# A change to a kernel

A Trainium2 kernel in Tile for eight cores. Each change is traced through the code before it is run; then its result is given, and at the end why.

## The inputs

From the reference program:

~~~python
kernel_name = 'mk_seq_preln_d1_jaxref_r4_c3c013'
~~~

The reference program's inputs, by name, type and shape, before any split over the cores:

~~~text
L0_attn_x: bfloat16 [4, 2048, 512]
L0_attn_time_maa_k: bfloat16 [1, 1, 512]
L0_attn_time_maa_v: bfloat16 [1, 1, 512]
L0_attn_time_maa_r: bfloat16 [1, 1, 512]
L0_attn_time_maa_g: bfloat16 [1, 1, 512]
L0_attn_time_decay: bfloat16 [32, 1]
L0_attn_time_faaaa: bfloat16 [32, 1]
L0_attn_Wr: bfloat16 [512, 512]
L0_attn_Wk: bfloat16 [512, 512]
L0_attn_Wv: bfloat16 [512, 512]
L0_attn_Wg: bfloat16 [512, 512]
L0_attn_Wo: bfloat16 [512, 512]
L0_attn_gamma: bfloat16 [512]
L0_attn_beta: bfloat16 [512]
L0_ffn_W0: bfloat16 [2048, 512]
L0_ffn_bias0: bfloat16 [2048]
L0_ffn_W1: bfloat16 [512, 2048]
L0_ffn_bias1: bfloat16 [512]
~~~

## The kernel

This version passes the check below.

~~~python
from concourse import mybir, bass
BF = mybir.dt.bfloat16
F32 = mybir.dt.float32
I32 = mybir.dt.int32
ALU = mybir.AluOpType
ACT = mybir.ActivationFunctionType
AX = mybir.AxisListType
P = 128
C = 512
NB = 4
NT = 8
H = 32
NF = 16
EPS_LN = 1e-5
EPS_GN = 1e-5 * 144
def input_shard_spec():
    return {}
def kernel(tc, ins, outs):
    nc = tc.nc
    ins = {k: v[tuple(slice(None) for _ in v.shape)] for k, v in ins.items()}
    outs = [o[tuple(slice(None) for _ in o.shape)] for o in outs]
    out = outs[0]
    V, S, G, PE = nc.vector, nc.scalar, nc.gpsimd, nc.tensor
    from contextlib import ExitStack
    with ExitStack() as es:
        sb = es.enter_context(tc.sbuf_pool(name="sb", bufs=1))
        wk = es.enter_context(tc.sbuf_pool(name="wk", bufs=2))
        ps = es.enter_context(tc.psum_pool(name="ps", bufs=1))
        dr = es.enter_context(tc.tile_pool(name="dr", bufs=1, space=bass.MemoryType.DRAM))
        es.enter_context(tc.manual_schedule(engines={mybir.EngineType.Pool}))
        es_early = ExitStack()
        ea = es_early.enter_context(tc.sbuf_pool(name="ea", bufs=1))
        tpb = ps.tile([P, 512], F32, name="tpb")
        half = [0]
        def pmm(name, tag="mm", dt=F32):
            if tag == "tp":
                half[0] ^= 1
                t = tpb[:, 256 * half[0]:256 * half[0] + 256]
                return t if dt == F32 else t.bitcast(dt)
            n = 512 * (1 if dt == F32 else 2)
            return ps.tile([P, n], dt, name=name, tag=tag, bufs={"mm": 3, "sc": 2, "y": 2}[tag])
        def x4(name):
            return ea.tile([P, NB, 512], BF, name=name, tag="x4", bufs=4)
        pid_s = nc.sync.partition_id()
        xf = ins["L0_attn_x"].flatten_outer_dims()
        x = sb.tile([P, NT, C], BF, name="x")
        xh = ea.tile([1, C], BF, name="xh")
        for q in range(4):
            src = xf[bass.ds(pid_s * 1024 + q * 256, 256), :].rearrange("(t p) c -> p t c", p=P)
            nc.sync.dma_start(x[:, 2 * q:2 * q + 2, :], src)
            if q == 0:
                nc.sync.dma_start(xh[:], xf[bass.ds((pid_s * 1024 + 8191) % 8192, 1), :])
        def wT_load(pool, name, nb_out, nb_in):
            t = pool.tile([P, nb_in, nb_out * P], BF, name="wT_" + name)
            nc.sync.dma_start_transpose(t[:], ins[name])
            return t
        td = ins["L0_attn_time_decay"].flatten()
        tdm = ea.tile([8, NB], BF, name="tdm")
        nc.gpsimd.dma_start(tdm[:], td.rearrange("(b h) -> h b", h=8))
        tdu = ea.tile([P, 2, H], BF, name="tdu")
        nc.gpsimd.dma_start(tdu[:, 0, :], td.partition_broadcast(P))
        nc.gpsimd.dma_start(tdu[:, 1, :], ins["L0_attn_time_faaaa"].flatten().partition_broadcast(P))
        vr = ea.tile([16, P], BF, name="vr")
        vr2 = ea.tile([24, P], BF, name="vr2")
        for i, n in enumerate(["time_maa_k", "time_maa_v", "time_maa_r", "time_maa_g"]):
            nc.scalar.dma_start(vr[4 * i:4 * i + 4, :], ins["L0_attn_" + n].flatten().rearrange("(b p) -> b p", p=P))
        wv_nat = x4("wv_nat")
        nc.scalar.dma_start(wv_nat[:], ins["L0_attn_Wv"].rearrange("(o p) c -> p o c", p=P))
        wkT = wT_load(ea, "L0_attn_Wk", 4, 4)
        wrT = wT_load(ea, "L0_attn_Wr", 4, 4)
        wgT = wT_load(ea, "L0_attn_Wg", 4, 4)
        woT = wT_load(sb, "L0_attn_Wo", 4, 4)
        w0T = wT_load(sb, "L0_ffn_W0", NF, 4)
        w1T = wT_load(sb, "L0_ffn_W1", 4, NF)
        first = ExitStack()
        first.enter_context(tc.manual_schedule(engines={mybir.EngineType.PE, mybir.EngineType.Activation, mybir.EngineType.DVE}))
        warm = sb.tile([P, 256], BF, name="warm")
        V.memset(warm[:], 0.5)
        ident = sb.tile([P, P], BF, name="ident")
        V.memset(ident[:], 1.0)
        blk = sb.tile([P, 8, 16], BF, name="blk")
        V.memset(blk[:], 1.0)
        sel = ea.tile([8, P], BF, name="sel")
        V.memset(sel[:], 1.0)
        It = ea.tile([P, 64], BF, name="It")
        V.memset(It[:], 1.0)
        alt = ea.tile([P, 4, 2], F32, name="alt")
        V.memset(alt[:, :, 0:1], 0.0)
        V.memset(alt[:, :, 1:2], 1.0)
        G.affine_select(out=ident[:], in_=ident[:], pattern=[[1, P]], compare_op=ALU.is_equal, fill=0.0, base=0, channel_multiplier=-1)
        G.affine_select(out=blk[:], in_=blk[:], pattern=[[-16, 8], [0, 16]], compare_op=ALU.is_ge, fill=0.0, base=0, channel_multiplier=1)
        G.affine_select(out=blk[:], in_=blk[:], pattern=[[16, 8], [0, 16]], compare_op=ALU.is_ge, fill=0.0, base=15, channel_multiplier=-1)
        G.affine_select(out=sel[:], in_=sel[:], pattern=[[1, P]], compare_op=ALU.is_ge, fill=0.0, base=0, channel_multiplier=-16)
        G.affine_select(out=sel[:], in_=sel[:], pattern=[[-1, P]], compare_op=ALU.is_ge, fill=0.0, base=15, channel_multiplier=16)
        pid_v = nc.vector.partition_id()
        hm = sb.tile([P, 1], F32, name="hm")
        V.tensor_copy(hm[:], alt[:].rearrange("p a b -> p (a b)")[:, bass.ds(pid_v, 1)])
        hmb = ea.tile([1, 1], BF, name="hmb")
        V.tensor_copy(hmb[:], hm[0:1, :])
        cen = ea.tile([P, P], BF, name="cen")
        V.scalar_tensor_tensor(cen[:], blk[:].rearrange("p a b -> p (a b)"), -1.0 / 16, ident[:], ALU.mult, ALU.add)
        par = sb.tile([P, 2], F32, name="par")
        V.tensor_reduce(par[:], blk[:, :, 0:1].rearrange("p (g two) o -> p two (g o)", two=2), AX.X, ALU.add)
        e63 = ea.tile([P, 1], F32, name="e63")
        c64 = ea.tile([P, 17], F32, name="c64")
        ci = ea.tile([P, 64], F32, name="ci")
        Et = ea.tile([P, 64], F32, name="Et")
        for q in range(2):
            r = slice(64 * q, 64 * q + 64)
            G.iota(e63[r, :], [[0, 1]], base=63, channel_multiplier=-1, allow_small_or_imprecise_dtypes=True)
            G.iota(Et[r, :], [[1, 64]], base=-1, channel_multiplier=-1, allow_small_or_imprecise_dtypes=True)
            G.affine_select(out=It[r, :], in_=It[r, :], pattern=[[1, 64]], compare_op=ALU.is_equal, fill=0.0, base=0, channel_multiplier=-1)
        for q in range(2):
            r = slice(64 * q, 64 * q + 64)
            G.affine_select(out=Et[r, :], in_=Et[r, :], pattern=[[1, 64]], compare_op=ALU.is_gt, fill=1e34, base=0, channel_multiplier=-1)
        G.iota(c64[:], [[64, 17]], base=0, channel_multiplier=0, allow_small_or_imprecise_dtypes=True)
        G.iota(ci[:], [[1, 64]], base=0, channel_multiplier=0, allow_small_or_imprecise_dtypes=True)
        v = sb.tile([P, NT, C], BF, name="v")
        nc.gpsimd.dma_start(vr2[0:4, :], ins["L0_attn_gamma"].rearrange("(b p) -> b p", p=P))
        nc.gpsimd.dma_start(vr2[4:8, :], ins["L0_attn_beta"].rearrange("(b p) -> b p", p=P))
        nc.gpsimd.dma_start(vr2[8:24, :], ins["L0_ffn_bias0"].rearrange("(b p) -> b p", p=P))
        b1bc = sb.tile([P, C], BF, name="b1bc")
        nc.gpsimd.dma_start(b1bc[:], ins["L0_ffn_bias1"].partition_broadcast(P))
        def rsqrt_steps(o, var, n, scale, eps, tag):
            v = wk.tile([P, n], F32, name="rs_v" + tag, bufs=2)
            b = wk.tile([P, n], F32, name="rs_b" + tag, bufs=2)
            y = wk.tile([P, n], F32, name="rs_y" + tag, bufs=2)
            y2 = wk.tile([P, n], F32, name="rs_z" + tag, bufs=2)
            yield V.tensor_scalar(v[:], var, 0.5 * scale, 0.5 * eps, ALU.mult, ALU.add)
            yield V.tensor_scalar(y[:].bitcast(I32), v[:].bitcast(I32), -0.5, 1597463007.0 - 4194304.0, ALU.mult, ALU.add)
            for src, dst in ((y[:], y2[:]), (y2[:], o)):
                if n == 1:
                    yield V.tensor_scalar(b[:], src, src, v[:], ALU.mult, ALU.mult)
                    yield V.tensor_scalar(dst, b[:], 1.5, src, ALU.subtract, ALU.mult)
                else:
                    yield V.tensor_tensor(b[:], src, src, ALU.mult)
                    yield V.tensor_tensor(b[:], b[:], v[:], ALU.mult)
                    yield V.scalar_tensor_tensor(dst, b[:], 1.5, src, ALU.subtract, ALU.mult)
        def weave(steps, work):
            work = list(work)
            for _ in steps:
                if work:
                    work.pop(0)()
            for fn in work:
                fn()
        lwrow = ea.tile([P, H], F32, name="lwrow")
        lwP = ea.tile([P, NB], F32, name="lwP")
        kwt = ea.tile([P, H, 16], BF, name="kwt")
        w64 = sb.tile([P, 17, NB], F32, name="w64")
        rwt = sb.tile([P, NB, 64], BF, name="rwt")
        vec = sb.tile([P, 40], F32, name="vec")
        def w64_table():
            for b in range(NB):
                S.activation(w64[:, :, b], c64[:], ACT.Exp, scale=lwP[:, b:b + 1])
        def rw_table():
            for b in range(NB):
                S.activation(rwt[:, b, :], ci[:], ACT.Exp, scale=lwP[:, b:b + 1])
        def late_vectors():
            vt2 = pmm("vt2", "tp", BF)
            PE.transpose(vt2[:, 0:24], vr2[:], ident[0:24, 0:24])
            V.tensor_copy(vec[:, 16:40], vt2[:, 0:24])
        def maa(i, b):
            return vec[:, 4 * i + b:4 * i + b + 1]
        wvT = ea.tile([P, NB, C], BF, name="wvT")
        def wv_centre(b):
            t = pmm("wvp")
            for o in range(4):
                PE.matmul(t[:, o * P:(o + 1) * P], wv_nat[:, o, b * P:(b + 1) * P], cen[:], start=True, stop=True)
            S.copy(wvT[:, b, :], t[:])
        O = 8
        xT = ea.tile([P, NB, 1024 + O], BF, name="xT")
        dT = ea.tile([P, NB, 1024], BF, name="dT")
        mv = ea.tile([P, NT + 1, 2], F32, name="mv")
        rst = ea.tile([P, NT + 1], F32, name="rst")
        V.memset(mv[:, 0, :], 1.0)
        xnh = ea.tile([1, C], BF, name="xnh")
        kT = sb.tile([P, NB, 1024], BF, name="kT")
        Sall = ea.tile([P, 17, NB, 32], F32, name="Sall")
        V.memset(Sall[:, 0], 0.0)
        D = sb.tile([P, 4, 8, 64], BF, name="D")
        xkvs, kvs = {}, {}
        dparts = {}
        def decay_a(g):
            lwg = lwrow[:].rearrange("p (b g q) -> p g b q", b=4, g=4, q=2)[:, g]
            da = wk.tile([P, 4, 2, 64], F32, name="da", tag="f2k", bufs=2)
            Eb = Et[:].unsqueeze(1).unsqueeze(1).to_broadcast([P, 4, 2, 64])
            G.tensor_tensor(da[:], lwg.unsqueeze(3).to_broadcast([P, 4, 2, 64]), Eb, ALU.mult)
            dparts["a", g] = da
        def decay_b(g):
            S.activation(D[:, g], dparts["a", g][:].rearrange("p b q i -> p (b q) i"), ACT.Exp)
        def decay_u(g):
            ug = tdu[:, 1, :].rearrange("p (b g q) -> p g b q", b=4, g=4, q=2)[:, g]
            Ib = It[:].unsqueeze(1).unsqueeze(1).to_broadcast([P, 4, 2, 64])
            ud = ea.tile([P, 4, 2, 64], BF, name="ud", bufs=3)
            G.tensor_tensor(ud[:], ug.unsqueeze(3).to_broadcast([P, 4, 2, 64]), Ib, ALU.mult)
            dparts[g] = ud
        def decay_table(g):
            V.tensor_tensor(D[:, g], D[:, g], dparts[g][:].rearrange("p b q i -> p (b q) i"), ALU.add)
        def stats(i):
            st = wk.tile([P, 6], F32, name="st", bufs=4)
            V.bn_stats(st[:], x[:, i, :])
            V.bn_aggr(mv[:, 1 + i, :], st[:])
        def halo_stats():
            sth = ea.tile([1, 6], F32, name="sth")
            V.bn_stats(sth[:], xh[:])
            V.bn_aggr(mv[0:1, 0, :], sth[:])
        def inv_std(q0, q1):
            c0 = 2 * q0 + (1 if q0 else 0)
            c1 = 2 * q1 + 3
            return rsqrt_steps(rst[:, c0:c1], mv[:, c0:c1, 1], c1 - c0, 1.0, EPS_LN, "lhmn"[q0])
        tps = {}
        def ln_apply(i):
            xi = ea.tile([P, C], BF, name="xn", bufs=3)
            V.tensor_scalar(xi[:], x[:, i, :], mv[:, 1 + i, 0:1], rst[:, 1 + i:2 + i], ALU.subtract, ALU.mult)
            tps[i] = xi
        def ln_transpose(q):
            tps["t", q] = tp = pmm("xtp", "mm", BF)
            for j, i in enumerate((2 * q, 2 * q + 1)):
                for b in range(NB):
                    PE.transpose(tp[:, b * 256 + j * P:b * 256 + (j + 1) * P], tps[i][:, b * P:(b + 1) * P], ident[:])
        def ln_copy(q):
            S.copy(xT[:, :, O + q * 256:O + (q + 1) * 256], tps["t", q][:].rearrange("p (b t) -> p b t", b=NB))
        def shift_diff(q, E):
            lo, hi = q * 256, (q + 1) * 256
            E.tensor_tensor(dT[:, :, lo:hi], xT[:, :, O + lo - 1:O + hi - 1], xT[:, :, O + lo:O + hi], ALU.subtract)
        def mix_alloc(q):
            xkv = x4("xkv")
            xkvs[q] = xkv[:, :, 0:256], xkv[:, :, 256:512]
        def k_mix(q):
            lo, hi = q * 256, (q + 1) * 256
            xk = xkvs[q][0]
            return ([lambda b=b: V.tensor_scalar(xk[:, b, :], dT[:, b, lo:hi], maa(0, b), None, ALU.mult) for b in range(NB)]
                    + [lambda: V.tensor_tensor(xk, xk, xT[:, :, O + lo:O + hi], ALU.add)])
        def v_mix(q):
            lo, hi = q * 256, (q + 1) * 256
            for b in range(NB):
                S.activation(xkvs[q][1][:, b, :], dT[:, b, lo:hi], ACT.Copy, scale=maa(1, b))
        def v_add(q):
            lo, hi = q * 256, (q + 1) * 256
            xv = xkvs[q][1]
            G.tensor_tensor(xv, xv, xT[:, :, O + lo:O + hi], ALU.add)
        def k_proj(q, m):
            lo, hi = q * 256, (q + 1) * 256
            t = pmm("kp")
            for mm in range(2):
                for b in range(NB):
                    PE.matmul(t[:, mm * 256:mm * 256 + 256], wkT[:, b, (m + mm) * P:(m + mm + 1) * P], xkvs[q][0][:, b, :], start=(b == 0), stop=(b == NB - 1))
            S.copy(kT[:, m:m + 2, lo:hi], t[:].rearrange("p (m t) -> p m t", m=2))
        def v_proj(q, j):
            i = 2 * q + j
            t = pmm("vp", "sc")
            for b in range(NB):
                PE.matmul(t[:], xkvs[q][1][:, b, j * P:(j + 1) * P], wvT[:, b, :], start=(b == 0), stop=(b == NB - 1))
            S.copy(v[:, i, :], t[:])
        def kw_transpose(i):
            kvs["t", i] = tk = pmm("tk", "tp", BF)
            for b in range(NB):
                PE.transpose(tk[:, b * P:(b + 1) * P], kT[:, b, i * P:(i + 1) * P], ident[:])
        def kw_scale(i):
            kw = wk.tile([P, C], BF, name="kw", bufs=3)
            V.tensor_tensor(kw[:], kvs["t", i][:, 0:C], kwt[:].rearrange("p h n -> p (h n)"), ALU.mult)
            kvs[i] = kw
        def kv_outer(q):
            kvs["kv", q] = kv = [pmm("kv", "y") for _ in range(2)]
            for j in range(2):
                i = 2 * q + j
                for p in range(16):
                    b, g = p // 4, p % 4
                    for h in range(2):
                        r = slice(64 * h, 64 * h + 64)
                        PE.matmul(kv[h][32 * g:32 * g + 32, j * 128 + b * 32:j * 128 + b * 32 + 32], kvs[i][r, 32 * p:32 * p + 32],
                                  v[r, i, 32 * p:32 * p + 32], start=True, stop=True, tile_position=(64 * h, 32 * g))
        def state_steps(q):
            for j in range(2):
                for h in range(2):
                    c = 4 * q + 2 * j + h
                    yield V.tensor_tensor(Sall[:, c + 1], Sall[:, c], w64[:, 1, :].unsqueeze(2).to_broadcast([P, NB, 32]), ALU.mult)
                    yield V.tensor_tensor(Sall[:, c + 1], Sall[:, c + 1], kvs["kv", q][h][:, j * 128:(j + 1) * 128].rearrange("p (b c) -> p b c", b=4), ALU.add)
        rT = sb.tile([P, NB, 1024], BF, name="rT")
        gT = sb.tile([P, NB, 1024], BF, name="gT")
        rg = {}
        def r_mix(hf):
            lo, hi = hf * 512, (hf + 1) * 512
            rg[0, hf] = xr = x4("xr")
            add = G.tensor_tensor
            if hf == 0:
                mul = [lambda b=b: V.tensor_scalar(xr[:, b, :], dT[:, b, lo:hi], maa(2, b), None, ALU.mult) for b in range(NB)]
            else:
                mul = [lambda b=b: S.activation(xr[:, b, :], dT[:, b, lo:hi], ACT.Copy, scale=maa(2, b)) for b in range(NB)]
            return (mul
                    + [lambda: add(xr[:], xr[:], xT[:, :, O + lo:O + hi], ALU.add)])
        def g_mix(hf):
            lo, hi = hf * 512, (hf + 1) * 512
            rg[1, hf] = xg = x4("xg")
            if hf == 0:
                mul = [lambda b=b: V.tensor_scalar(xg[:, b, :], dT[:, b, lo:hi], maa(3, b), None, ALU.mult) for b in range(NB)]
            else:
                mul = [lambda b=b: S.activation(xg[:, b, :], dT[:, b, lo:hi], ACT.Copy, scale=maa(3, b)) for b in range(NB)]
            return (mul + [lambda: (G if hf else V).tensor_tensor(xg[:], xg[:], xT[:, :, O + lo:O + hi], ALU.add)])
        def run(fns):
            for fn in fns:
                fn()
        def rg_proj(k, hf, m):
            w = wgT if k else wrT
            rg["t", k, hf, m] = t = pmm("rgp")
            for b in range(NB):
                PE.matmul(t[:], w[:, b, m * P:(m + 1) * P], rg[k, hf][:, b, :], start=(b == 0), stop=(b == NB - 1))
        def rg_copy(k, hf, m):
            lo, hi = hf * 512, (hf + 1) * 512
            if k:
                S.activation(gT[:, m, lo:hi], rg["t", k, hf, m][:], ACT.Silu)
            else:
                S.copy(rT[:, m, lo:hi], rg["t", k, hf, m][:])
        wps = pmm("wps", "y")
        def warm_up(n):
            for _ in range(n):
                PE.matmul(wps[:, 0:256], warm[:, 0:P], warm[:], start=True, stop=True)
        warm_up(26)
        S.activation(lwrow[:], tdu[:, 0, :], ACT.Exp)
        lp = pmm("lp", "tp")
        PE.matmul(lp[:, 0:NB], sel[:], tdm[:], start=True, stop=True)
        S.activation(lwP[:], lp[:, 0:NB], ACT.Exp)
        stats(0)
        stats(1)
        halo_stats()
        weave(inv_std(0, 0), [lambda: V.tensor_scalar(lwrow[:], lwrow[:], 1e4, 1e-30, ALU.min, ALU.max),
                              lambda: V.tensor_scalar(lwrow[:], lwrow[:], -1.0, None, ALU.mult),
                              lambda: V.tensor_scalar(lwP[:], lwP[:], 1e4, -1.0, ALU.min, ALU.mult)])
        decay_a(0)
        decay_a(1)
        for b in range(3):
            wv_centre(b)
        S.activation(kwt[:], lwrow[:].unsqueeze(2).to_broadcast([P, H, 16]), ACT.Exp, scale=e63[:])
        ln_apply(0)
        ln_apply(1)
        V.tensor_scalar(xnh[:], xh[:], mv[0:1, 0, 0:1], rst[0:1, 0:1], ALU.subtract, ALU.mult)
        ln_transpose(0)
        hp = pmm("hp", "tp")
        for b in range(NB):
            PE.matmul(hp[:, b:b + 1], xnh[0:1, b * P:(b + 1) * P], hmb[0:1, 0:1], start=True, stop=True)
        ln_copy(0)
        wv_centre(3)
        vt = pmm("vt", "tp", BF)
        PE.transpose(vt[:, 0:16], vr[:], ident[0:16, 0:16])
        warm_up(28)
        decay_b(0)
        decay_b(1)
        decay_u(0)
        decay_u(1)
        decay_a(2)
        decay_a(3)
        stats(2)
        stats(3)
        V.tensor_copy(xT[:, :, O - 1:O], hp[:, 0:NB].unsqueeze(2))
        V.tensor_copy(vec[:, 0:16], vt[:, 0:16])
        mix_alloc(0)
        weave(inv_std(1, 1), [lambda: shift_diff(0, V)] + k_mix(0))
        v_mix(0)
        v_add(0)
        decay_u(2)
        ln_apply(2)
        ln_apply(3)
        k_proj(0, 0)
        ln_transpose(1)
        ln_copy(1)
        k_proj(0, 2)
        stats(4)
        stats(5)
        mix_alloc(1)
        weave(inv_std(2, 2), [lambda: shift_diff(1, V)] + k_mix(1))
        v_mix(1)
        v_add(1)
        v_proj(0, 0)
        v_proj(0, 1)
        ln_apply(4)
        ln_apply(5)
        stats(6)
        stats(7)
        kw_transpose(0)
        kw_transpose(1)
        kw_scale(0)
        kw_scale(1)
        w64_table()
        k_proj(1, 0)
        ln_transpose(2)
        ln_copy(2)
        k_proj(1, 2)
        mix_alloc(2)
        weave(inv_std(3, 3), [lambda: shift_diff(2, V)] + k_mix(2))
        v_mix(2)
        v_add(2)
        v_proj(1, 0)
        v_proj(1, 1)
        kw_transpose(2)
        kw_transpose(3)
        kv_outer(0)
        weave(state_steps(0), [lambda: ln_apply(6), lambda: ln_apply(7), lambda: kw_scale(2), lambda: kw_scale(3), lambda: decay_table(0)])
        decay_u(3)
        k_proj(2, 0)
        ln_transpose(3)
        ln_copy(3)
        k_proj(2, 2)
        mix_alloc(3)
        run([lambda: shift_diff(3, V)] + k_mix(3))
        v_mix(3)
        v_add(3)
        kv_outer(1)
        v_proj(2, 0)
        v_proj(2, 1)
        decay_b(2)
        decay_b(3)
        kw_transpose(4)
        kw_transpose(5)
        xr0 = r_mix(0)
        weave(state_steps(1), xr0[:2] + [lambda: kw_scale(4), lambda: kw_scale(5)] + xr0[2:])
        k_proj(3, 0)
        k_proj(3, 2)
        kv_outer(2)
        rw_table()
        weave(state_steps(2), [lambda g=g: decay_table(g) for g in (1, 2, 3)])
        v_proj(3, 0)
        v_proj(3, 1)
        kw_transpose(6)
        kw_transpose(7)
        kw_scale(6)
        kw_scale(7)
        rg_proj(0, 0, 0)
        rg_copy(0, 0, 0)
        kv_outer(3)
        xg0 = g_mix(0)
        xg1 = g_mix(1)
        weave(state_steps(3), xg0)
        xg1[0]()
        for m in (1, 2, 3):
            rg_proj(0, 0, m)
            rg_copy(0, 0, m)
            xg1[m]()
        Sx = ea.tile([P, 9, NB * 32], BF, name="Sx")
        Sme = ea.tile([P, NB * 32], BF, name="Sme")
        V.tensor_copy(Sme[:], Sall[:, 16].rearrange("p b c -> p (b c)"))
        V.memset(Sx[:, 0], 0.0)
        late_vectors()
        with tc.collective(replica_groups=[list(range(8))], shared_outs=[Sx[:]], sems=1) as cc:
            n = cc.remote_dma_broadcast_einops(Sx[:, 1:9, :], Sme[:], remote_sem=cc.sems[0], repeat="R p f -> S p R f")
            cc.wait_inc(cc.sems[0], n, acquire=[Sx[:]])
        Sin = ea.tile([P, NB, 32], F32, name="Sin")
        sc3 = sb.tile([P, 16, NB, 32], BF, name="sc3")
        sc2s = {}
        def take_state():
            marks["Sin"] = name_of(V.tensor_scalar(Sin[:].rearrange("p b c -> p (b c)"), Sx[:].rearrange("p r f -> p (r f)")[:, bass.ds(pid_v * 128, 128)], hm[:], None, ALU.mult))
        def states_a(c, E):
            sc2s[c] = sc2 = wk.tile([P, 4, NB, 32], F32, name="sc2", tag="f2k", bufs=2)
            E.tensor_tensor(sc2[:], w64[:, c:c + 4, :].unsqueeze(3).to_broadcast([P, 4, NB, 32]),
                            Sin[:].unsqueeze(1).to_broadcast([P, 4, NB, 32]), ALU.mult)
        def states_b(c, E):
            E.tensor_tensor(sc3[:, c:c + 4], sc2s[c][:], Sall[:, c:c + 4], ALU.add)
        smask = blk[:].rearrange("p a b -> p (a b)").rearrange("p (g c) -> p g c", g=4)
        x1s, zTs = {}, {}
        marks = {}
        NOSYNC = mybir.DependencyInfo(mybir.DependencyClass.NoSync, mybir.DependencyReason.DATA)
        def name_of(inst):
            return (inst.ins if hasattr(inst, "ins") else inst).name
        def hold(inst, mark):
            if mark in marks:
                tc.add_manual_dep(inst.ins if hasattr(inst, "ins") else inst, marks[mark], NOSYNC, reason="earlier tiles first")
        def attn(i, t0, when=None):
            ts = slice(i * P, (i + 1) * P)
            L = {}
            rTi = rT[:, :, ts].rearrange("p b (q i) -> p b q i", q=2)
            out = []
            def at(key, t):
                def put(fn):
                    out.append((when[key] if when and key in when else t0 + t, fn))
                    return fn
                return put
            for s in range(2):
                @at(f"rAB{s}", -2.4 + 0.6 * s)
                def _(s=s):
                    if s == 0:
                        L["rAB"] = wk.tile([P, NB, 2, 2, 64], BF, name="rAB", bufs=2)
                    if i == 0 or i >= 3:
                        m = V.tensor_scalar(L["rAB"][:, :, :, s, :], rTi, par[:, s:s + 1], None, ALU.mult)
                    else:
                        m = S.activation(L["rAB"][:, :, :, s, :], rTi, ACT.Copy, scale=par[:, s:s + 1])
                    if i >= 4:
                        hold(m, "x2_2")
            @at("rw", -6.0)
            def _():
                L["rw"] = wk.tile([P, NB, 2, 64], BF, name="rw", bufs=2)
                m = (G if i >= 2 else V).tensor_tensor(L["rw"][:], rTi, rwt[:].unsqueeze(2).to_broadcast([P, NB, 2, 64]), ALU.mult)
            for g in range(4):
                @at(f"sc{g}", 0.5 * g if g < 2 else 0.2 + 0.6 * (g - 1))
                def _(g=g):
                    L["t", g] = t = pmm("scp", "sc")
                    for q in range(2):
                        for b in range(NB):
                            c = 2 * i + q
                            PE.matmul(t[64 * q:64 * q + 64, b * 128:(b + 1) * 128], kT[32 * g:32 * g + 32, b, c * 64:c * 64 + 64],
                                      L["rAB"][32 * g:32 * g + 32, b, q].rearrange("p a i -> p (a i)"), start=True, stop=True,
                                      tile_position=(32 * g, 64 * q))
                @at(f"m{g}", 0.6 + 0.6 * g)
                def _(g=g):
                    L[g] = a = wk.tile([P, NB, 2, 64], BF, name="attm", bufs=5)
                    m = V.tensor_tensor(a[:].rearrange("p b q i -> p (b q) i"), L["t", g][:].rearrange("p (h i) -> p h i", i=64), D[:, g], ALU.mult)
                    if i >= 4:
                        hold(m, "x2_2")
            @at("sbd", -5.5)
            def _():
                L["sbd"] = sbd = wk.tile([P, 2, NB, 4, 32], BF, name="sbd", bufs=2)
                (G if i >= 2 else V).tensor_tensor(sbd[:].rearrange("p q b g c -> p (q b) g c"),
                                sc3[:, 2 * i:2 * i + 2].rearrange("p q b c -> p (q b) c").unsqueeze(2).to_broadcast([P, 8, 4, 32]),
                                smask.unsqueeze(1).to_broadcast([P, 8, 4, 32]), ALU.mult)
            for gs, t in (((0, 1), 3.2), ((2, 3), 3.8)):
                @at(f"av{gs[0]}", t)
                def _(gs=gs):
                    if gs[0] == 0:
                        L["yp"] = pmm("yp", "y")
                    for g in gs:
                        for b in range(NB):
                            for s in range(2):
                                h = 8 * b + 2 * g + s
                                for q in range(2):
                                    r = slice(64 * q, 64 * q + 64)
                                    PE.matmul(L["yp"][r, h * 16:h * 16 + 16], L[g][r, b, s, :], v[r, i, h * 16:h * 16 + 16], start=(h == 0), stop=False,
                                              tile_position=(64 * q, 64 * q), skip_group_check=True)
            @at("inter", 4.4)
            def _():
                for b in range(NB):
                    for q in range(2):
                        PE.matmul(L["yp"][64 * q:64 * q + 64, b * P:(b + 1) * P], L["rw"][:, b, q],
                                  L["sbd"][:, q, b].rearrange("p g c -> p (g c)"), start=False, stop=True, tile_position=(0, 64 * q),
                                  skip_group_check=True)
            @at("ysq", 4.9)
            def _():
                L["ysq"] = wk.tile([P, C], F32, name="ysq", tag="f2k", bufs=2)
                S.activation(L["ysq"][:], L["yp"][:], ACT.Square)
            @at("ysb", 5.4)
            def _():
                L["ysb"] = wk.tile([P, C], BF, name="ysb", bufs=2)
                marks[f"ysb{i}"] = name_of(S.copy(L["ysb"][:], L["yp"][:]))
            @at("vs", 5.6)
            def _():
                L["vs"] = wk.tile([P, H], F32, name="vs", bufs=2)
                L["rs"] = wk.tile([P, H], F32, name="rs", bufs=2)
                V.tensor_reduce(L["vs"][:], L["ysq"][:].rearrange("p (h n) -> p h n", n=16), AX.X, ALU.add)
                L["gn"] = rsqrt_steps(L["rs"][:], L["vs"][:], H, 1.0 / 16, EPS_GN, "g")
            for k in range(8):
                at(f"gn{k}", 6.4 + 0.22 * k)(lambda: next(L["gn"]))
            @at("yn", 8.5)
            def _():
                L["yn"] = yn = wk.tile([P, C], BF, name="yn", bufs=2)
                marks[f"yn{i}"] = name_of(V.tensor_tensor(yn[:].rearrange("p (h n) -> p h n", n=16), L["ysb"][:].rearrange("p (h n) -> p h n", n=16),
                                L["rs"][:].unsqueeze(2).to_broadcast([P, H, 16]), ALU.mult))
            @at("gt", 9.2)
            def _():
                L["ty"] = ty = pmm("ty", "tp", BF)
                for b in range(NB):
                    PE.transpose(ty[:, b * P:(b + 1) * P], L["yn"][:, b * P:(b + 1) * P], ident[:])
            for b in range(NB):
                @at(f"zn{b}", 9.7 + 0.35 * b)
                def _(b=b):
                    if b == 0:
                        L["zn"] = wk.tile([P, NB, P], BF, name="zn", bufs=2)
                    S.activation(L["zn"][:, b, :], L["ty"][:, b * P:(b + 1) * P], ACT.Identity, bias=vec[:, 20 + b:21 + b], scale=vec[:, 16 + b:17 + b])
            @at("z", 11.2)
            def _():
                L["z"] = wk.tile([P, NB, P], BF, name="z", bufs=2)
                V.tensor_tensor(L["z"][:], L["zn"][:], gT[:, :, ts], ALU.mult)
            @at("op", 11.8)
            def _():
                L["o"] = o = pmm("op", "y")
                for b in range(NB):
                    PE.matmul(o[:], L["z"][:, b, :], woT[:, b, :], start=(b == 0), stop=(b == NB - 1))
            @at("x1", 13.0)
            def _():
                L["x1"] = wk.tile([P, C], BF, name="x1", bufs=2)
                V.tensor_tensor(L["x1"][:], L["o"][:], x[:, i, :], ALU.add)
            @at("st", 13.7)
            def _():
                L["st"] = wk.tile([P, 6], F32, name="st2", bufs=2)
                V.bn_stats(L["st"][:], L["x1"][:])
            @at("mv", 14.4)
            def _():
                L["mv"] = wk.tile([P, 2], F32, name="mv2", bufs=2)
                V.bn_aggr(L["mv"][:], L["st"][:])
                L["rs2"] = wk.tile([P, 1], F32, name="rs2", bufs=2)
                L["ln"] = rsqrt_steps(L["rs2"][:], L["mv"][:, 1:2], 1, 1.0, EPS_LN, "2")
            for k in range(6):
                at(f"ln{k}", 14.6 + 0.22 * k)(lambda: next(L["ln"]))
            @at("x1b", 15.5)
            def _():
                x1s[i] = wk.tile([P, C], BF, name="x1b", bufs=5)
                G.tensor_tensor(x1s[i][:], L["x1"][:], b1bc[:], ALU.add)
            @at("x2", 16.7)
            def _():
                L["x2"] = wk.tile([P, C], BF, name="x2", bufs=2)
                marks[f"x2_{i}"] = name_of(V.tensor_scalar(L["x2"][:], L["x1"][:], L["mv"][:, 0:1], L["rs2"][:], ALU.subtract, ALU.mult))
            @at("tz", 17.2)
            def _():
                zTs[i] = wk.tile([P, NB, P], BF, name="zT", bufs=3)
                L["tz"] = tz = pmm("tz", "tp", BF)
                for b in range(NB):
                    PE.transpose(tz[:, b * P:(b + 1) * P], L["x2"][:, b * P:(b + 1) * P], ident[:])
            @at("zt", 17.6)
            def _():
                marks[f"zt{i}"] = name_of(S.copy(zTs[i][:], L["tz"][:, 0:512].rearrange("p (b t) -> p b t", b=NB)))
            return out
        la, pieces, cc = None, None, None
        of = out.flatten_outer_dims().rearrange("(r t p) c -> r t p c", r=8, t=NT)
        NDR = 2
        HALF = (0, 256), (256, 512)
        cuts = {i: HALF if i >= 6 else ((0, C),) for i in range(NT)}
        parts = [(i, c0, c1) for i in range(NT) for c0, c1 in cuts[i]]
        def send(i, ot, c0, c1):
            k = parts.index((i, c0, c1))
            sem = cc.sems[k]
            n = cc.remote_dma_broadcast_einops(pieces[k][:], ot[:, c0:c1], remote_sem=sem, repeat="R p f -> S R p f" if k < NDR else "R p f -> S p R f")
            cc.wait_inc(sem, n, acquire=[pieces[k][:]])
            nc.sync.dma_start(of[:, i] if k < NDR else of[:, i, :, c0:c1].rearrange("r p c -> p r c"), pieces[k][:])
        def ffn(i):
            L = {}
            def up(f):
                if f == 0:
                    L["h"] = la.tile([P, NF, P], BF, name="hT", bufs=3)
                L["t"] = t = pmm("fp")
                for o in range(2):
                    for b in range(NB):
                        PE.matmul(t[:, o * P:(o + 1) * P], w0T[:, b, (f + o) * P:(f + o + 1) * P], zTs[i][:, b, :], start=(b == 0), stop=(b == NB - 1))
                for o in range(2):
                    S.activation(L["h"][:, f + o, :], t[:, o * P:(o + 1) * P], ACT.Gelu, bias=vec[:, 24 + f + o:25 + f + o])
            def down(f, n, c0, c1):
                if f == 0:
                    L["e", c0] = pmm("ep")
                    if c0 == 0:
                        L["ot"] = la.tile([P, C], BF, name="ot", bufs=4)
                for f in range(f, f + n):
                    PE.matmul(L["e", c0][:, c0:c1], L["h"][:, f, :], w1T[:, f, c0:c1], start=(f == 0), stop=(f == NF - 1))
                if f == NF - 1:
                    V.tensor_tensor(L["ot"][:, c0:c1], L["e", c0][:, c0:c1], x1s[i][:, c0:c1], ALU.add)
                    send(i, L["ot"], c0, c1)
            ups = [lambda f=f: up(f) for f in range(0, NF, 2)]
            n = 2 * len(cuts[i])
            return ups, [lambda f=f, c0=c0, c1=c1: down(f, n, c0, c1) for c0, c1 in cuts[i] for f in range(0, NF, n)]
        units = []
        def spread(work, t0, t1):
            for k, fn in enumerate(work):
                units.append((t0 + (t1 - t0) * k / len(work), fn))
        def chain(key, n, t0, dt=0.22):
            return {f"{key}{k}": t0 + dt * k for k in range(n)}
        first_tiles = [
            dict(rAB0=0.0, rAB1=0.3, sc0=0.6, sc1=0.7, m0=1.0, m1=1.6, sc2=2.0, sc3=2.1, m2=2.5, m3=3.1, rw=3.2, av0=4.9, av2=5.0, sbd=5.9, inter=5.95,
                 ysq=7.0, ysb=7.5, vs=7.6, **chain("gn", 8, 8.2, 0.2), yn=10.0, gt=10.9, **chain("zn", 4, 11.2, 0.3), z=12.7, op=13.2, x1=14.3,
                 st=15.0, mv=15.8, **chain("ln", 6, 16.0), x1b=15.3, x2=17.4, tz=17.8, zt=18.05),
            dict(rAB0=0.1, rAB1=0.4, sc0=3.45, sc1=3.5, m0=6.1, m1=6.6, rw=6.9, sc2=7.2, sc3=8.05, m2=10.7, m3=11.3, sbd=11.9, av0=11.95, av2=12.1,
                 inter=13.9, ysq=14.6, ysb=15.0, vs=15.7, **chain("gn", 8, 16.1), yn=17.95, gt=22.1, **chain("zn", 4, 22.6, 0.3), z=24.1, op=24.6,
                 x1=25.6, st=28.3, mv=28.6, **chain("ln", 6, 28.8), x1b=26.5, x2=30.1, tz=30.4, zt=30.6),
            dict(rAB0=8.6, rAB1=9.2, sc0=11.92, sc1=11.93, m0=12.8, m1=13.4, sc2=13.95, sc3=13.96, rw=13.0, sbd=14.0, m2=18.4, m3=19.0, av0=20.4, av2=20.8,
                 inter=22.5, ysq=24.0, ysb=24.4, vs=24.6, **chain("gn", 8, 25.3), yn=27.5, gt=28.3, **chain("zn", 4, 28.7, 0.3), z=30.2, op=30.45,
                 x1=31.7, st=32.4, mv=33.1, **chain("ln", 6, 33.3), x1b=32.0, x2=34.6, tz=35.0, zt=35.2),
            dict(rAB0=27.6, rAB1=27.7, sc0=29.5, sc1=29.55, m0=30.35, m1=30.4, sc2=30.66, sc3=30.67, rw=31.0, sbd=31.5, m2=34.7, m3=34.8, av0=35.4, av2=35.5,
                 inter=35.6)]
        for i, t0 in enumerate([0.0, 0.0, 15.7, 30.9, 39.0, 50.0, 61.0, 72.0]):
            units += attn(i, t0, first_tiles[i] if i < 4 else None)
        units += [(4.0, take_state), (4.2, lambda: states_a(0, V)), (4.8, lambda: states_b(0, V))]
        for k, t in ((1, 5.9), (2, 14.2), (3, 16.0)):
            units += [(t, lambda k=k: states_a(4 * k, G)), (t + 0.2, lambda k=k: states_b(4 * k, G))]
        units += [(0.2, xg1[4])]
        xr1 = r_mix(1)
        units += list(zip((4.3, 5.0, 5.6, 7.9, 8.3), xr1))
        for k, hf, ts in ((1, 0, (-0.2, 0.8, 2.3, 3.6)), (1, 1, (7.3, 8.1, 9.0, 11.0)), (0, 1, (13.98, 15.0, 16.2, 17.3))):
            for m, t in enumerate(ts):
                units += [(t, lambda k=k, hf=hf, m=m: rg_proj(k, hf, m)), (min(t + (1.15 if t != 11.0 else 1.5), 18.0), lambda k=k, hf=hf, m=m: rg_copy(k, hf, m))]
        gload = ea.tile([P, 1], F32, name="gload")
        units.append((13.0, lambda: S.activation(gload[:], vec[:, 0:1], ACT.Gelu)))
        ups, downs = zip(*[ffn(i) for i in range(NT)])
        spread(ups[0], 22.9, 28.75)
        spread(downs[0], 28.75, 36.5)
        spread(ups[1], 31.0, 38.0)
        for i, t0, t1 in ((2, 38.0, 49.0), (3, 49.0, 60.0), (4, 60.0, 71.0), (5, 71.0, 82.0), (6, 82.0, 93.0)):
            spread(ups[i], t0, t1)
            spread(downs[i - 1], t0 + 0.3, t1 + 0.3)
        spread(downs[6], 94.0, 98.0)
        spread(ups[7], 98.0, 102.0)
        spread(downs[7], 102.0, 106.0)
        units.sort(key=lambda u: u[0])
        cces = ExitStack()
        for t, fn in units:
            if t >= 35.3:
                first.close()
            if la is None and t >= 18.15:
                es_early.close()
                la = es.enter_context(tc.sbuf_pool(name="la", bufs=1))
                pieces = [dr.tile([8, P, C], BF, name=f"piece{i}") if i < NDR else la.tile([P, 8, c1 - c0], BF, name=f"piece{i}")
                          for i, (_, c0, c1) in enumerate(parts)]
                cc = cces.enter_context(tc.collective(replica_groups=[list(range(8))], shared_outs=[p[:] for p in pieces], sems=len(parts)))
            fn()
        cces.close()
~~~

## The check

Each version is built for the chip and then run in the instruction-level simulator with its race detector on. The run must end, and the outputs must be finite and agree with the reference within bounds. A version can fail by a data race, a semaphore race, a deadlock, NaN or inf, wrong values, a read of memory that it has not written, or a refusal by the build. The simulator fills memory that was never written with NaN and refuses most reads of bytes that still belong to an earlier tile. Tile gives a tile its slot at its first write; tiles of one tag take their slots in the order in which the code first writes them, while other ready work may be reordered; a deadlock over slots is found when the kernel is built.

## Change 1, to the kernel above

~~~diff
--- before.py
+++ after.py
@@ -292,11 +292,9 @@
         def g_mix(hf):
             lo, hi = hf * 512, (hf + 1) * 512
             rg[1, hf] = xg = x4("xg")
-            if hf == 0:
-                mul = [lambda b=b: V.tensor_scalar(xg[:, b, :], dT[:, b, lo:hi], maa(3, b), None, ALU.mult) for b in range(NB)]
-            else:
-                mul = [lambda b=b: S.activation(xg[:, b, :], dT[:, b, lo:hi], ACT.Copy, scale=maa(3, b)) for b in range(NB)]
-            return (mul + [lambda: (G if hf else V).tensor_tensor(xg[:], xg[:], xT[:, :, O + lo:O + hi], ALU.add)])
+            mul = [lambda b=b: S.activation(xg[:, b, :], dT[:, b, lo:hi], ACT.Copy, scale=maa(3, b)) for b in range(NB)]
+            cut = ((G, 0, 4),) if hf else ((G, 0, 2), (V, 2, 4))
+            return mul + [lambda E=E, a=a, z=z: E.tensor_tensor(xg[:, a:z, :], xg[:, a:z, :], xT[:, a:z, O + lo:O + hi], ALU.add) for E, a, z in cut]
         def run(fns):
             for fn in fns:
                 fn()
@@ -418,8 +416,14 @@
         kv_outer(2)
         rw_table()
         weave(state_steps(2), [lambda g=g: decay_table(g) for g in (1, 2, 3)])
+        xg0 = g_mix(0)
+        xg0[0]()
         v_proj(3, 0)
+        xg0[1]()
         v_proj(3, 1)
+        xg0[4]()
+        xg0[2]()
+        xg0[3]()
         kw_transpose(6)
         kw_transpose(7)
         kw_scale(6)
@@ -427,18 +431,18 @@
         rg_proj(0, 0, 0)
         rg_copy(0, 0, 0)
         kv_outer(3)
-        xg0 = g_mix(0)
+        xg0[5]()
+        Sx = ea.tile([P, 9, NB * 32], BF, name="Sx")
+        Sme = ea.tile([P, NB * 32], BF, name="Sme")
+        V.memset(Sx[:, 0], 0.0)
+        weave(state_steps(3), [])
         xg1 = g_mix(1)
-        weave(state_steps(3), xg0)
         xg1[0]()
         for m in (1, 2, 3):
             rg_proj(0, 0, m)
             rg_copy(0, 0, m)
             xg1[m]()
-        Sx = ea.tile([P, 9, NB * 32], BF, name="Sx")
-        Sme = ea.tile([P, NB * 32], BF, name="Sme")
         V.tensor_copy(Sme[:], Sall[:, 16].rearrange("p b c -> p (b c)"))
-        V.memset(Sx[:, 0], 0.0)
         late_vectors()
         with tc.collective(replica_groups=[list(range(8))], shared_outs=[Sx[:]], sems=1) as cc:
             n = cc.remote_dma_broadcast_einops(Sx[:, 1:9, :], Sme[:], remote_sem=cc.sems[0], repeat="R p f -> S p R f")
@@ -653,9 +657,9 @@
                  st=15.0, mv=15.8, **chain("ln", 6, 16.0), x1b=15.3, x2=17.4, tz=17.8, zt=18.05),
             dict(rAB0=0.1, rAB1=0.4, sc0=3.45, sc1=3.5, m0=6.1, m1=6.6, rw=6.9, sc2=7.2, sc3=8.05, m2=10.7, m3=11.3, sbd=11.9, av0=11.95, av2=12.1,
                  inter=13.9, ysq=14.6, ysb=15.0, vs=15.7, **chain("gn", 8, 16.1), yn=17.95, gt=22.1, **chain("zn", 4, 22.6, 0.3), z=24.1, op=24.6,
-                 x1=25.6, st=28.3, mv=28.6, **chain("ln", 6, 28.8), x1b=26.5, x2=30.1, tz=30.4, zt=30.6),
+                 x1=25.6, st=28.3, mv=28.6, **chain("ln", 6, 28.8), x1b=26.5, x2=30.1, tz=30.45, zt=30.6),
             dict(rAB0=8.6, rAB1=9.2, sc0=11.92, sc1=11.93, m0=12.8, m1=13.4, sc2=13.95, sc3=13.96, rw=13.0, sbd=14.0, m2=18.4, m3=19.0, av0=20.4, av2=20.8,
-                 inter=22.5, ysq=24.0, ysb=24.4, vs=24.6, **chain("gn", 8, 25.3), yn=27.5, gt=28.3, **chain("zn", 4, 28.7, 0.3), z=30.2, op=30.45,
+                 inter=22.5, ysq=24.0, ysb=24.4, vs=24.6, **chain("gn", 8, 25.3), yn=27.5, gt=28.3, **chain("zn", 4, 28.7, 0.3), z=29.65, op=30.0,
                  x1=31.7, st=32.4, mv=33.1, **chain("ln", 6, 33.3), x1b=32.0, x2=34.6, tz=35.0, zt=35.2),
             dict(rAB0=27.6, rAB1=27.7, sc0=29.5, sc1=29.55, m0=30.35, m1=30.4, sc2=30.66, sc3=30.67, rw=31.0, sbd=31.5, m2=34.7, m3=34.8, av0=35.4, av2=35.5,
                  inter=35.6)]
@@ -673,8 +677,8 @@
         gload = ea.tile([P, 1], F32, name="gload")
         units.append((13.0, lambda: S.activation(gload[:], vec[:, 0:1], ACT.Gelu)))
         ups, downs = zip(*[ffn(i) for i in range(NT)])
-        spread(ups[0], 22.9, 28.75)
-        spread(downs[0], 28.75, 36.5)
+        spread(ups[0], 23.6, 28.75)
+        spread(downs[0], 28.75, 33.15)
         spread(ups[1], 31.0, 38.0)
         for i, t0, t1 in ((2, 38.0, 49.0), (3, 49.0, 60.0), (4, 60.0, 71.0), (5, 71.0, 82.0), (6, 82.0, 93.0)):
             spread(ups[i], t0, t1)
~~~

### Trace

1. Diff, hunk by hunk.
- `g_mix`: the `xg0` multiplies move from `V.tensor_scalar` to `S.activation(... ACT.Copy, scale=maa(3, b))`. The half-0 add splits into G on blocks 0:2 and V on blocks 2:4. Touches tag `x4`, `dT`, `vec[:, 12:16]` and `xT`.
- Before and after `v_proj(3, *)`: `xg0 = g_mix(0)` moves up, and its items are called one by one as 0, 1, 4, 2, 3.
- After `kv_outer(3)`: `xg0[5]()`. `Sx`, `Sme` and the `Sx[:, 0]` memset move up, `state_steps(3)` is woven with an empty list, and `g_mix(1)` now follows it.
- Tile 1 `tz` goes 30.4 to 30.45; tile 2 `z` goes 30.2 to 29.65 and `op` 30.45 to 30.0. Touches `tpb` halves and PSUM tag `y`.
- `ups[0]` starts at 23.6; `downs[0]` ends at 33.15. Touches PSUM tag `mm`, `hT`, `ot`, the send on `cc.sems[0]` and `pieces[0]`.

2. Are the list indices right? For hf=0 `mul` holds items 0 to 3 and `cut` appends item 4 (G, 0:2) and item 5 (V, 2:4). The calls are 0, 1, 4, 2, 3, 5: all six, each once. Item 4 follows multiplies 0 and 1; item 5 follows 2 and 3. For hf=1 `cut` has one entry, so the list has five items. The callers use `xg1[0]`, `xg1[m]` for m=1..3 and `(0.2, xg1[4])`, so nothing is missing. The lambdas bind `E`, `a` and `z` by default argument; `lo` and `hi` belong to each `g_mix` call.

3. Operands of the new instructions. The activation reads `dT[:, b, 0:512]`, [128, 512] bf16 in SBUF, with a [128, 1] fp32 scale. The Trainium skill's ScalarE page allows scale as a per-partition pointer. `dT` columns 0:512 come from `shift_diff(0, V)` and `shift_diff(1, V)`, written far earlier. `vec[:, 12:16]` comes from `V.tensor_copy(vec[:, 0:16], vt[:, 0:16])`, also earlier. `late_vectors` writes only columns 16:40. The G add takes `xg[:, 0:2, :]` and `xT[:, 0:2, 8:520]`, both [128, 2, 512] in SBUF, so GpSimd touches no PSUM. These operands are legal and written.

4. Can S, G and V collide on `xg`? S writes blocks 2 and 3 while G may still add blocks 0 and 1: different bytes. G's add overlaps only S's earlier writes to blocks 0 and 1, and V's add only blocks 2 and 3. Tile records read-after-write on these tile accesses and emits the semaphores. The reader `rg_proj(1, 0, m)` first runs at unit time -0.2, after item 5 was written in the code. Every block has its producer before that read.

5. `x4` slots, four of them. First writes in order: `wv_nat`, xkv0, xkv1, xkv2, xkv3, `xr` half 0, `xg0`, `xg1`, `xr1`. With the move `xg0` is still seventh and `xg1` eighth. Seventh needs xkv1 released: its readers are `k_proj(1, 0)`, `k_proj(1, 2)`, `v_proj(1, 0)` and `v_proj(1, 1)`, all before `kv_outer(0)`. Eighth needs xkv2, last read by `v_proj(2, 1)`, before `kv_outer(2)`. `xr1` needs xkv3, last read by `v_proj(3, 1)`, and is first written at unit 4.3. No first write waits for a later reader.

6. Could the in-order queues lock around the moved calls? S: `rw_table`, `xg0[0]`, the copy of `v_proj(3, 0)`, `xg0[1]`, the copy of `v_proj(3, 1)`, `xg0[2]`, `xg0[3]`, `rg_copy(0, 0, 0)`. The copies wait on PE, which waits on xkv3 from `v_add(3)`, earlier on G. G's `xg0[4]` waits on `xg0[1]`, which waits on nothing later. V: `kw_scale(6)`, `kw_scale(7)`, `xg0[5]`, memset, `state_steps(3)`. `kv_outer(3)` on PE needs the two `y` slots released by `state_steps(2)`, earlier on V, and kw 6 and 7, also earlier on V. Every edge runs backwards in the written order.

7. Does `weave(state_steps(3), [])` still issue the steps? `for _ in steps` drains the generator regardless of `work`, so all eight V instructions issue. c runs 12 to 15 and `Sall[:, 16]` is complete before `V.tensor_copy(Sme[:], Sall[:, 16]...)`.

8. Does the early memset leave part of `Sx` unset or clash with the broadcast? The memset covers row 0 and the broadcast rows 1:9, and both precede `take_state`, whose slice covers a row in 0..7. The memset still precedes `tc.collective(... shared_outs=[Sx[:]])`. `Sx` is 9·128·2 = 2304 bytes and `Sme` 256, both the same size in the same pool, so the total does not grow.

9. Tile 2 timing. `zn` ends at 28.7 + 0.9 = 29.6, `z` is 29.65, `op` 30.0, `x1` 31.7: the chain stays ordered. `gT` for tile 2 comes from `rg_copy(1, 0, m)`, long before. Tag `y`: `yp` of tile 2 at 20.4 is last read at 24.4; `op` of tile 1 at 24.6 is read at 25.6; `op` of tile 2 at 30.0 is read at 31.7; `yp` of tile 3 starts at 35.4. Two slots suffice with nothing pending at 30.0.

10. `tpb` halves. Order: `gt` 1 at 22.1 (last read 23.5), `gt` 2 at 28.3 (last read 29.6), `tz` 1 at 30.45 (read 30.6), `tz` 2 at 35.0 (read 35.2). Each half's reads are written in the code before the toggle returns to it. `x2` of tile 1 at 30.1 precedes its `tz`, and `zt` 1 at 30.6 precedes `ups[1]` at 31.0.

11. `ups[0]` runs in steps of 5.15/8 = 0.644: 23.6, 24.24, ..., 28.11. `zTs[0]` is copied at 18.05. `downs[0]` has eight items in steps of 0.55: 28.75, 29.3, ..., 32.6. The first down follows the last up, so every `hT` block has been written. `ep` holds one of three `mm` slots from 28.75 to 32.6, less than the former end of 35.53. `fp` of `ups[1]` from 31.0 is written and read within one call, so two slots remain for it. `x1s[0]` exists since 15.3.

12. Does `send(0)` at 32.6 break something? It was at 35.53, past `if t >= 35.3: first.close()`; now it lies inside `first`. `la`, `pieces` and `cc` exist from the first unit at or above 18.15 (`m2` of tile 2 at 18.4). The earlier `Sx` collective also sits inside `first`, so that context accepts a broadcast and a wait. Part 0 still uses `cc.sems[0]` alone and `send(1)` comes later, so no increment can satisfy another part's wait. The eight cores run the same program; each broadcast reads `ot`, whose V add and PE matmuls need nothing written after the send. Whichever engine hosts the wait, which the printed lines do not show, it delays later work without forming a cycle.

13. Remaining slots: `hT` has three buffers and starts at 23.6, 31.0, 38.0; `ot` has four; `x1b` has five, written at 15.3, 26.5, 32.0. None binds earlier than before.

14. Weighing. No missing writer, slot inversion or shared semaphore was found. The riskiest new access is the split add on `xg0`, closed by the call order 0, 1, 4, 2, 3, then `xg0[5]()`, all before `rg_proj(1, 0, 0)`. Next is `send(0)` inside `first`, closed by its own semaphore and its backward-only dependences. The forecast is a pass.

Verdict before the run: it passes the check (chance of passing: 88 in 100).

### Result

The version passed the check.

## Why change 1 passed

A near version read memory that it had not written, or went out of bounds:

~~~text
concourse.bass_interp.WorkerFailure: Worker process crashed during simulation: 1 (exit code 1), 2 (exit code 1), 3 (exit code 1), 4 (exit code 1), 5 (exit code 1), 6 (exit code 1), 7 (exit code 1), 8 (exit code 1)
Worker 1 raised RuntimeError: Attempt to read data for sbuf tensor zn_1759 (id: 196) accessed memory that's potentially conflicting with
- zn_1311 (line 567, id: 138)
(The other workers' errors are in this exception's `raised`, and on stderr.)
~~~

From that version to this one:

~~~diff
--- before.py
+++ after.py
@@ -660,5 +660,5 @@
                  x1=25.6, st=28.3, mv=28.6, **chain("ln", 6, 28.8), x1b=26.5, x2=30.1, tz=30.45, zt=30.6),
             dict(rAB0=8.6, rAB1=9.2, sc0=11.92, sc1=11.93, m0=12.8, m1=13.4, sc2=13.95, sc3=13.96, rw=13.0, sbd=14.0, m2=18.4, m3=19.0, av0=20.4, av2=20.8,
-                 inter=22.5, ysq=24.0, ysb=24.4, vs=24.6, **chain("gn", 8, 25.3), yn=27.5, gt=28.3, **chain("zn", 4, 28.7, 0.3), z=29.5, op=30.0,
+                 inter=22.5, ysq=24.0, ysb=24.4, vs=24.6, **chain("gn", 8, 25.3), yn=27.5, gt=28.3, **chain("zn", 4, 28.7, 0.3), z=29.65, op=30.0,
                  x1=31.7, st=32.4, mv=33.1, **chain("ln", 6, 33.3), x1b=32.0, x2=34.6, tz=35.0, zt=35.2),
             dict(rAB0=27.6, rAB1=27.7, sc0=29.5, sc1=29.55, m0=30.35, m1=30.4, sc2=30.66, sc3=30.67, rw=31.0, sbd=31.5, m2=34.7, m3=34.8, av0=35.4, av2=35.5,
~~~

The change could most easily have broken in tile 2's `z`. `zn` is filled by four S activations at 28.7, 29.0, 29.3 and 29.6, one block each, and the V multiply at `z` reads all of `L["zn"][:]`. Units run in time order after `units.sort(key=lambda u: u[0])`, so `z` must come after 29.6. The passing line has `z=29.65`, 0.05 after `zn3`.

The near version had `z=29.5`. There `z` was written between `zn2` and `zn3`, so it read block 3 before any instruction of tile 2 had written it. `zn` has `bufs=2`: tile 2, the third to be written, takes a slot that an earlier tile used, likely tile 0's, so block 3 still held that tile's bytes. The message fits: a read of `zn_1759` meets memory conflicting with `zn_1311`. The tensor being read must be tile 2's `zn`, since the one line that differs moves only that read; the other is likely tile 0's, as the message does not number the tiles.

The deciding rule comes from the message and the check: the simulator refuses most reads of bytes that still belong to an earlier tile, and it refused this one. Tile orders a read after writes already traced, not after a later one. The base kernel was protected by `z=30.2`. The only line between the two versions is this one. On a chip the near version would likely multiply tile 0's block into tile 2 (not run).

The trace in hindsight. The forecast was right. Step 9 decided it: "`zn` ends at 28.7 + 0.9 = 29.6, `z` is 29.65". It treated the margin as one item in a chain and did not say that moving `z` below 29.6 would read an unwritten block; step 14 ranked the `xg0` add and `send(0)` as riskier. Recounted, the times of steps 9 to 11 hold: downs at 0.55 spacing end at 32.6, formerly 35.53, and ups at 0.644 end at 28.11. Step 12 left the host of the wait open and supposed that some engine hosts it; `cc.wait_inc` by default executes nothing and itself holds no engine, and this core's later reads and writes of `pieces[0]` wait for the count, which closes that doubt more simply. The pass also settles the early `Sx` memset and the `x4` order for the simulator.

To carry over. When a hand-set time list moves a whole-tile read earlier, compute the time of the last of the partial writes that fill that tile and check that the read still sorts after it.
